# A change to a kernel

A Trainium2 kernel in raw Bass. Each change is traced through the code before it is run; then its result is given, and at the end why.

## The inputs

From the reference program:

~~~python
kernel_name = 'mk_seq_postln_d1_jaxref_r8_9094c1'
~~~

The reference program's inputs, by name, type and shape:

~~~text
L0_attn_x: float32 [2, 512, 512]
L0_attn_in_proj_w: float32 [18560, 512]
L0_attn_conv_w: float32 [10240, 1, 4]
L0_attn_conv_b: float32 [10240]
L0_attn_dt_bias: float32 [128]
L0_attn_A_log: float32 [128]
L0_attn_D: float32 [128]
L0_attn_norm_w: float32 [8192]
L0_attn_out_proj_w: float32 [512, 8192]
L0_ffn_lora_A: float32 [8, 16, 512]
L0_ffn_lora_B: float32 [8, 512, 16]
L0_ffn_W: float32 [512, 512]
L0_ffn_bias: float32 [512]
L0_ffn_lora_weights: float32 [8]
~~~

## The kernel

This version passes the check below. Parts that the changes do not touch are left out, as marked.

~~~python
import concourse.bass as bass
from concourse import mybir
from contextlib import ExitStack
F32 = mybir.dt.float32
F32R = mybir.dt.float32r
ALU = mybir.AluOpType
ACT = mybir.ActivationFunctionType
AX = mybir.AxisListType
P = 128
BATCH, SEQ, HID = 2, 512, 512
TOK = BATCH * SEQ
KC = HID // P
HEADS, HD, NST, GROUPS, TAPS = 128, 64, 128, 8, 4
INTER = HEADS * HD
CHUNKS = TOK // P
CPB = CHUNKS // BATCH
UNITS = 2 * GROUPS
UH = HEADS // UNITS
UT = UH * HD // P
GW = INTER // GROUPS
EPS = 1e-5
BLK = 32
BY_DVE = frozenset([(0, 3), (0, 5)])
BY_POOL = frozenset([(0, 4)])
TURNED = sorted(BY_DVE | BY_POOL)
HALVES = (slice(0, HID // 2), slice(HID // 2, HID))
TILE_GATE, TILE_HS, TILE_B, TILE_C, TILE_DT = 0, INTER // P, 2 * INTER // P, 2 * INTER // P + GROUPS, 2 * INTER // P + 2 * GROUPS
WORK = [
    [[("G1", 0, (1,)), ("G1", 1, (1,))], [("G1", 2, (1,)), ("G1", 3, (1,))], [("H", 0, (0, 1))], [("H", 1, (0, 1))],
     [("H", 2, (0, 1))], [("H", 3, (0, 1))], [("G0", 0, (0,)), ("G0", 1, (0,))], [("G0", 2, (0,)), ("G0", 3, (0,))]],
    [[("G1", 0, (1,)), ("G1", 1, (1,))], [("G1", 2, (1,)), ("G1", 3, (1,)), ("B", 0, (0, 1))],
     [("C", 0, (0, 1))], [("H", 0, (0, 1))], [("H", 1, (0, 1))], [("H", 2, (0, 1)), ("G0", 0, (0,))],
     [("H", 3, (0, 1)), ("G0", 1, (0,))], [("G0", 2, (0,)), ("G0", 3, (0,))]],
]
FIRST = [("DT", 0, (0, 1)), ("B", 0, (0, 1)), ("G0", 0, (0,)), ("C", 0, (0, 1)), ("G0", 1, (0,)), ("H", 0, (0, 1)),
         ("H", 1, (0, 1)), ("H", 2, (0, 1)), ("H", 3, (0, 1)), ("G0", 2, (0,)), ("G0", 3, (0,))]
class Tile:
    def __init__(self, kind, j, batches, n, item, e):
        self.kind, self.j, self.batches, self.n, self.item, self.e = kind, j, batches, n, item, e
def _tiles(work, e):
    out, n, item = [], 0, 0
    for step_e, chunk, (kind, j, batches) in work:
        out.append((step_e, chunk, Tile(kind, j, batches, n, item, step_e)))
        n, item = n + 1, item + len(batches)
    return out, n, item
_pro, PRE_TILES, PRE_ITEMS = _tiles([(1, 7, w) for w in FIRST], 1)
PROLOGUE = [t for _, _, t in _pro]
_all, GRP_TILES, GRP_ITEMS = _tiles([(e, c, w) for e in range(2) for c in range(8) for w in WORK[e][c]], 0)
STEP_TILES = [[[t for te, tc, t in _all if (te, tc) == (e, c)] for c in range(8)] for e in range(2)]
LOOP_TILES = [t for _, _, t in _all]
BANKS = 3
assert PRE_ITEMS % BANKS == 0 and GRP_ITEMS % BANKS == 0 and GRP_TILES % 2 == 0
WO_LOADS = {STEP_TILES[0][4][0].n: (0, 1, (0, 1, 2, 3)), STEP_TILES[1][4][0].n: (1, 0, (0, 1)), 2: (0, 0, (2, 3))}
def wait(eng, sem, value):
    if not (isinstance(value, int) and value <= 0):
        eng.wait_ge(sem, value)
def bcast(ap, at, n):
    dims = [list(d) for d in ap.ap]
    return bass.AP(tensor=ap.tensor, offset=ap.offset, ap=dims[:at] + [[0, n]] + dims[at:])
def mixer_ffn_kernel(nc, x_t, x_tok, w_t, unit_chan, group_chan, dt_bias, a_log, wo_t,
                     ffn_w, lora_a, lora_b, lora_w, ffn_bias, eye, upper, out):
    ctx = ExitStack()
    with ctx:
        def sb(name, shape, dt=F32):
            return ctx.enter_context(nc.sbuf_tensor(name, shape, dt))
        def sem(name):
            return ctx.enter_context(nc.semaphore(name))
        def pair(name):
            return [sem(f"{name}{i}") for i in range(2)]
        acum_d = nc.dram_tensor("acum_d", (CHUNKS, HEADS, P), F32, kind="Internal").ap()
        eacum_d = nc.dram_tensor("eacum_d", (CHUNKS, 2, HEADS // 2, P), F32, kind="Internal").ap()
        elast_d = nc.dram_tensor("elast_d", (HEADS, CHUNKS), F32, kind="Internal").ap()
        turned_d = nc.dram_tensor("turned_d", (2, UT, BLK, UT * P), F32, kind="Internal").ap()
        tok_d = nc.dram_tensor("tok_d", (P, UNITS, 3 * CHUNKS * UH), F32, kind="Internal").ap()
# ... lines 75 to 78 left out
        c_new = sb("c_new", [P, TOK])
# ... lines 80 to 122 left out
        proj = [ctx.enter_context(nc.psum_tensor(f"proj{i}", [P, SEQ], F32)) for i in range(BANKS)]
        p_hid = ctx.enter_context(nc.psum_tensor("p_hid", [P, UH, HD], F32))
        p_yd = ctx.enter_context(nc.psum_tensor("p_yd", [P, UT, P], F32))
        p_st = ctx.enter_context(nc.psum_tensor("p_st", [P, 512], F32))
        p_out = ctx.enter_context(nc.psum_tensor("p_out", [P, HID], F32))
        p_misc = ctx.enter_context(nc.psum_tensor("p_misc", [P, 512], F32))
# ... lines 129 to 133 left out
        w_hi_ready, w_lo_ready = sem("w_hi_ready"), sem("w_lo_ready")
        wo_hi_ready, wo_lo_ready = sem("wo_hi_ready"), sem("wo_lo_ready")
        proj_ready = sem("proj_ready")
        proj_free = [sem(f"proj_free{i}") for i in range(BANKS)]
        tap3_done, tap2_done, tap1_done = sem("tap3_done"), sem("tap2_done"), sem("tap1_done")
        hs_ready, b_ready, c_ready = sem("hs_ready"), sem("b_ready"), sem("c_ready")
        hid_ready, xdt_ready, xd_ready = sem("hid_ready"), sem("xdt_ready"), sem("xd_ready")
        blocks_turned, blocks_stored, x_here, dt_blk_ready = sem("blocks_turned"), sem("blocks_stored"), sem("x_here"), sem("dt_blk_ready")
# ... lines 142 to 172 left out
        G = GROUPS - 1
        FFN_BANK = lambda t: proj[1 + t % 2][:]
        LAST_BANKS = (FFN_BANK(CHUNKS - 1), p_hid[:].rearrange("p a b -> p (a b)"))
        block = ctx.enter_context(nc.Block())
        def step(g, e, c):
            return g * 16 + (8 * e + c)
        def carried(g, e, c):
            return g * 12 + (6 * e + 3 * (c // CPB) + c % CPB)
        def updates(g, e, c):
            return g * 12 + (6 * e + 3 * (c // CPB) + min(c % CPB + 1, 3))
        def bslot(c):
            return c - c // CPB
        def decays(g, e, c):
            return g * 8 + (4 * e + 2 * (c // CPB) + min(c % CPB, 2))
        def after(e, c):
            return (0, e, c + 1) if c < 7 else ((0, 1, 0) if e == 0 else (1, 0, 0))
        def ahead(e, c, n):
            k = 8 * e + c + n
            return k // 16, k % 16 // 8, k % 8
        def dslot(c):
            return 0 if c % 2 else 1 + c // 2 % 2
        def decay_round(g, e, c):
            return 8 * g + (4 * e + c // 2 + 1) if c % 2 else 4 * g + (2 * e + c // 4 + 1)
        def turn_n(g, e, c):
            return g * len(TURNED) + (TURNED.index((e, c)) + 1)
        def hid_n(g, e, c):
            return g * (16 - len(TURNED)) + sum(1 for k in range(8 * e + c + 1) if (k // 8, k % 8) not in TURNED)
        def turn_at(g, e, c, last):
            o, te, tc = ahead(e, c, 2)
            return (g + o, te, tc) if (te, tc) in TURNED and not (last and o) else None
        def tile_n(g, t):
            return t.n if g is None else g * GRP_TILES + (PRE_TILES + t.n)
        def item_n(g, t, i):
            return t.item + i if g is None else g * GRP_ITEMS + (PRE_ITEMS + t.item + i)
        def bank(t, i):
            return (t.item + i) % BANKS
        def bank_use(g, t, i):
            k = (t.item + i) // BANKS + 1
            return k if g is None else g * (GRP_ITEMS // BANKS) + (PRE_ITEMS // BANKS + k)
        def conv_n(g, t, i):
            if g is None:
                return sum(2 for s in PROLOGUE if s.kind in "BCH" and s.n < t.n) + i + 1
            before = sum(2 for s in LOOP_TILES if s.kind in "BCH" and s.n < t.n)
            return g * (2 * (2 * UT + 2)) + (2 * (UT + 2) + before + i + 1)
        def unit_of(g, t):
            if g is None:
                return 0
            return 2 * g + (t.e if t.kind == "G1" else t.e + 1)
        def uslot_of(t):
            return t.e if t.kind == "G1" else 1 - t.e
        def wslot(g, t):
            return (t.n if g is None else PRE_TILES + t.n) % 2
        def tiles_of(e, c, last):
            return [t for t in STEP_TILES[e][c] if not (last and e == 1 and t.kind != "G1")]
        def split_after(e, c, i, last):
            n = STEP_TILES[e][c][i].n + 2
            off, t = divmod(n, GRP_TILES)
            t = LOOP_TILES[t]
            if last and (off or (t.e == 1 and t.kind != "G1")):
                return None
            return off, t
        def groups(body):
            for g in range(GROUPS):
                body(g, g == GROUPS - 1)
        def raw_round(g, t):
            return t.n // 2 + 1 if g is None else g * (GRP_TILES // 2) + ((PRE_TILES + t.n) // 2 + 1)
        def wo_src(j):
            return wo_raw[:, j, :] if j < 2 else c_new[:, (j - 2) * HID:(j - 1) * HID]
        def chan_count(g, t):
            if g is None:
                return 16
            return 48 * g + (32 if t.e == 0 else 80)
        def free_w(eng, g, t):
            seq = PROLOGUE if g is None else LOOP_TILES
            k = t.n - 2
            if k >= 0:
                eng.wait_ge(proj_ready, item_n(g, seq[k], len(seq[k].batches) - 1) + 1)
            elif g is not None:
                if g == 0:
                    p = PROLOGUE[k]
                    eng.wait_ge(proj_ready, item_n(None, p, len(p.batches) - 1) + 1)
                else:
                    p = LOOP_TILES[k]
                    eng.wait_ge(proj_ready, item_n(g - 1, p, len(p.batches) - 1) + 1)
        def load_unit(q, u, slot):
            q.dma_start(tok[:, slot].rearrange("p a b c -> p (a b c)"),
                         tok_d[:, bass.ds(u, 1), :].rearrange("p o n -> p (o n)")).then_inc(unit_loaded[slot], 16)
            load_elast(q, u, slot)
        def load_elast(q, u, slot):
            src = elast_d[bass.ds(u * UH, UH), :].rearrange("a b -> (a b)")
            q.dma_start(elast[:, slot].rearrange("p a b -> p (a b)"),
                         bass.AP(tensor=src.tensor, offset=src.offset, ap=[[0, P], [1, UH * CHUNKS]])).then_inc(unit_loaded[slot], 16)
        def load_channels(q, u, slot):
            q.dma_start(uch[:, slot, :], unit_chan[bass.ds(u, 1)].rearrange("o p n -> p (o n)")).then_inc(unit_loaded[slot], 16)
        def load_group(q, g):
            q.dma_start(gch[:].rearrange("p a b -> p (a b)"),
                         group_chan[bass.ds(g, 1)].rearrange("o p n -> p (o n)")).then_inc(group_loaded, 16)
        def load_decay(q, g, e, c):
            wait(q, yd_ready, step(g, e, c) - (1 if c % 2 else 3))
            src = acum_d[c, (2 * g + e) * UH:(2 * g + e + 1) * UH, :]
            q.dma_start(decay[:, dslot(c)].rearrange("p a b -> p (a b)"),
                        bass.AP(tensor=src.tensor, offset=src.offset, ap=[[0, P], [1, UH * P]])).then_inc(decay_loaded[dslot(c)], 16)
        def load_eac(q, g, e, c):
            wait(q, dh_ready, 0 if step(g, e, c) == 1 else step(g, e, c))
            for h2 in range(2):
                src = eacum_d[c, h2, (2 * g + e) * UT:(2 * g + e + 1) * UT, :]
                q.dma_start(eac[h2 * HD:(h2 + 1) * HD].rearrange("p a b -> p (a b)"),
                             bass.AP(tensor=src.tensor, offset=src.offset,
                                     ap=[[0, HD], [1, UT * P]])).then_inc(eac_loaded, 16)
        @block.sync
        def _(sp):
            def store_blocks(g, e, c):
                n = turn_n(g, e, c)
                sp.wait_ge(blocks_turned, n)
                wait(sp, x_here, 64 * (n - 2))
                sp.dma_start(turned_d[n % 2].rearrange("i a n -> (i a) n"),
                             x_blk[:].rearrange("p q j b -> p (q j b)")).then_inc(blocks_stored, 16)
            def load_blocks(g, e, c):
                n = turn_n(g, e, c)
                sp.wait_ge(blocks_stored, 16 * n)
                wait(sp, x_here, 64 * (n - 1))
                wait(sp, xdt_ready, step(g, e, c) - 1)
                for q in range(UT):
                    sp.dma_start(x_tok_sb[q * BLK:(q + 1) * BLK, n % 2].rearrange("a i j b -> a i (j b)"),
                                 turned_d[n % 2, :, :, q * P:(q + 1) * P].rearrange("i a n -> a i n")).then_inc(x_here, 16)
            def load_w(g, t):
                n = tile_n(g, t) - 1
                if g is None and t.n < 2:
                    n = 0
                wait(sp, w_hi_ready, n)
                wait(sp, w_lo_ready, n)
                sp.dma_start(raw[:, wslot(g, t), :], w_src(g, t)).then_inc(raw_loaded[wslot(g, t)], 16)
            def load_wo(g, e, j):
                n = (2 * g + (e - 1)) * UT + (j + 1)
                wait(sp, wo_hi_ready, n)
                wait(sp, wo_lo_ready, n)
                sp.dma_start(wo_src(j), wo_t[bass.ds((2 * g + e) * UT + j, 1)].rearrange("o p n -> p (o n)")
                             ).then_inc(wo_loaded[j], 16)
            def w_src(g, t):
                if t.kind == "DT":
                    at = TILE_DT
                elif t.kind in "BC":
                    at = {"B": TILE_B, "C": TILE_C}[t.kind] + (0 if g is None else g + 1)
                else:
                    at = (TILE_HS if t.kind == "H" else TILE_GATE) + unit_of(g, t) * UT + t.j
                return w_t[bass.ds(at, 1)].rearrange("o p n -> p (o n)")
            load_w(None, PROLOGUE[0])
            for b in range(BATCH):
                for k in range(KC):
                    sp.dma_start(x_raw[:, k, b * SEQ:(b + 1) * SEQ], x_t[:, k, b * SEQ:(b + 1) * SEQ]).then_inc(x_loaded[b][k], 16)
                if b == 0:
                    load_w(None, PROLOGUE[1])
            for t in PROLOGUE[2:9]:
                load_w(None, t)
            sp.wait_ge(scanned, 2)
            sp.dma_start(acum_d.rearrange("c h l -> h c l"), sc[2].rearrange("h (c l) -> h c l", c=CHUNKS)).then_inc(acum_stored, 16)
# ... lines 329 to 334 left out
            load_decay(sp, 0, 0, 0)
            load_w(None, PROLOGUE[9])
            load_decay(sp, 0, 0, 1)
            load_w(None, PROLOGUE[10])
            sp.wait_ge(eacum_stored, 48)
            load_eac(sp, 0, 0, 1)
            for slot in range(2):
                sp.wait_ge(unit_loaded[slot], 16)
                load_elast(sp, slot, slot)
            load_w(0, LOOP_TILES[0])
            sp.wait_ge(c_ready, 2)
            for j in range(UT):
                load_wo(0, 0, j)
            sp.wait_ge(tok_laid, 4)
            sp.wait_ge(dt_laid, 1)
            sp.dma_start(tok_d.rearrange("p u n -> p (u n)"),
                         tok_all.rearrange("p u q c h -> p (u q c h)")).then_inc(toks_stored, 16)
            load_w(0, LOOP_TILES[1])
            load_decay(sp, 0, 0, 2)
            def load_tile(g, t, last):
                if last and t.e == 1 and t.kind != "G1":
                    return
                load_w(g, t)
                if t.n in WO_LOADS:
                    off, we, js = WO_LOADS[t.n]
                    if not (last and off) and (g + off, we) != (0, 0):
                        for j in js:
                            load_wo(g + off, we, j)
            load_tile(0, LOOP_TILES[2], False)
            load_tile(0, LOOP_TILES[3], False)
            sp.wait_ge(toks_stored, 16)
            sp.wait_ge(tok_here, 1)
            def body(g, last):
                for e in range(2):
                    for c in range(8):
                        o1, e1, c1 = ahead(e, c, 1)
                        if c1 % CPB and not (last and o1) and (g, e, c) != (0, 0, 0):
                            load_eac(sp, g + o1, e1, c1)
                        od, ed, cd = ahead(e, c, 2 if c % 2 else 4)
                        if not (last and od):
                            load_decay(sp, g + od, ed, cd)
                        turned = turn_at(g, e, c, last)
                        if turned:
                            store_blocks(*turned)
                        tiles = tiles_of(e, c, last)
                        for i, t in enumerate(tiles):
                            off, n = divmod(t.n + 4, GRP_TILES)
                            if not (last and off):
                                load_tile(g + off, LOOP_TILES[n], last)
                            if i == 0 and turned:
                                load_blocks(*turned)
                        if not tiles and turned:
                            load_blocks(*turned)
                        if g == 0 and e == 0:
                            sp.dma_start(acc[:, c, :], x_tok[:, c, :]).then_inc(acc_loaded, 16)
                        if c == 7 and not last:
                            load_channels(sp, 2 * g + (e + 2), e)
                            load_unit(sp, 2 * g + (e + 2), e)
                        if e == 0 and c == 4 and not last:
                            load_group(sp, g + 1)
                        if last and (e, c) == (0, 7):
                            for dst, src in ((ffn_w_sb, ffn_w), (lora_a_sb, lora_a), (lora_b_sb, lora_b),
                                             (bias_sb, bass.AP(tensor=ffn_bias.tensor, offset=0, ap=[[0, P], [1, HID]])),
                                             (lw[:], lora_w)):
                                sp.dma_start(dst, src).then_inc(ffn_loaded, 16)
            groups(body)
            for t in range(CHUNKS):
                if t < CHUNKS - 1:
                    sp.wait_ge(normed, t + 1)
                else:
                    sp.wait_ge(last_normed, 1)
                sp.dma_start(out[t], acc[:, t, :]).then_inc(stored, 16)
            sp.wait_ge(stored, 16 * CHUNKS)
        @block.tensor
        def _(pe):
            def project(g, t):
                n = tile_n(g, t)
                ws = wslot(g, t)
                pe.wait_ge(w_hi_ready, n + 1)
                pe.wait_ge(w_lo_ready, n + 1)
                for i, b in enumerate(t.batches):
                    dst = proj[bank(t, i)]
                    wait(pe, proj_free[bank(t, i)], bank_use(g, t, i) - 1)
                    cols = slice(b * SEQ, (b + 1) * SEQ)
                    for k in range(KC):
                        if t.kind == "DT":
                            pe.wait_ge(x_lo_ready, KC * i + k + 1)
                        nc.tensor.matmul(dst[:], w_hi[:, ws, k, :], x_hi[:, k, cols], start=(k == 0), stop=False)
                        nc.tensor.matmul(dst[:], w_hi[:, ws, k, :], x_lo[:, k, cols], start=False, stop=False)
                        mm = nc.tensor.matmul(dst[:], w_lo[:, ws, k, :], x_hi[:, k, cols], start=False, stop=(k == KC - 1))
                    mm.then_inc(proj_ready, 1)
            def front(g, e, c):
                u = 2 * g + e
                if (e, c) not in TURNED:
                    wait(pe, xdt_ready, step(g, e, c))
                    if c == 0 or c == CPB:
                        pe.wait_ge(hs_ready, 8 * u + (8 if c else 7 if u else 4))
                    for j in range(UT):
# ... lines 433 to 435 left out
                if e == 0:
                    if c % CPB == 0:
                        pe.wait_ge(b_ready, 2 * g + 2)
                        pe.wait_ge(c_ready, 2 * g + 2)
                    wait(pe, cb_taken, 8 * g + c)
                    wait(pe, var_taken, 8 * g - 2 + min(c, 2))
# ... lines 442 to 468 left out
            def carried_out(g, e, c):
                pe.wait_ge(state_ready, updates(g, e, c - 1))
                for j in range(UT):
                    mm = nc.tensor.matmul(p_st[:, j * P:(j + 1) * P],
                                          state[:, 2 * j:2 * j + 2, :].rearrange("p a b -> p (a b)"),
                                          cT[:, c * P:(c + 1) * P], start=True, stop=True)
                mm.then_inc(yoff_ready, 1)
            def norm_sum(g, c, last):
                pe.wait_ge(sqs_ready, step(g, 1, c) + 1)
                pe.wait_ge(cb_taken, 8 * g + (8 if c < 6 or last else c + 3))
                wait(pe, var_taken, 8 * g + c)
                if last:
                    nc.tensor.matmul(p_misc[:, 2 * P:2 * P + 1], sqs[:, c, :], ones[:], start=True, stop=False)
                mm = nc.tensor.matmul(p_misc[:, 2 * P:2 * P + 1], last_sqs(c) if last else sqs[:, c, :], ones[:], start=not last, stop=True)
                mm.then_inc(var_ready, 1)
            def to_tokens(n, src):
                banks = [p_hid[:].rearrange("p a b -> p (a b)"), p_yd[:].rearrange("p a b -> p (a b)")]
                for h in range(2):
                    if n == 2:
                        pe.wait_ge(dt_turned, h + 1)
                    else:
                        wait(pe, tok_laid, n + h - 3)
                    for i in range(4):
                        mm = nc.tensor.transpose(banks[h][:, i * P:(i + 1) * P], src[:, (4 * h + i) * P:(4 * h + i + 1) * P], ident[:])
                    mm.then_inc(pe_pre, 1)
# ... lines 494 to 498 left out
                        if tile.kind == "G1" and tile.e == 1:
# ... lines 500 to 503 left out
            def turn(t):
                pe.wait_ge(centred, t + 1)
                wait(pe, yt_copied, t)
                for k in range(KC):
                    mm = nc.tensor.transpose(proj[0][:, k * P:(k + 1) * P], acc[:, t, k * P:(k + 1) * P], ident[:])
                mm.then_inc(ln_turned, 1)
            def ffn(t, between=None):
                pe.wait_ge(w_folded, KC)
                wait(pe, ffn_sum, t - 1)
                pe.wait_ge(yt_copied, t + 1)
                for k in range(KC):
                    if k == 2 and between is not None:
                        turn(between)
                    mm = nc.tensor.matmul(FFN_BANK(t), yT(t)[:, k, :], ffn_w_sb[:, k, :], start=(k == 0), stop=(k == KC - 1))
                mm.then_inc(ffn_out, 1)
            def last_ffn():
                t = CHUNKS - 1
                wait(pe, ffn_sum, t - 1)
                pe.wait_ge(yt_copied, t + 1)
                for bank_of, cols in zip(LAST_BANKS, HALVES):
                    for k in range(KC):
                        mm = nc.tensor.matmul(bank_of[:, cols], yT(t)[:, k, :], ffn_w_sb[:, k, cols], start=(k == 0), stop=(k == KC - 1))
                    mm.then_inc(ffn_out, 1)
            def running_sums():
                for h, psum in enumerate((p_st, p_out)):
                    pe.wait_ge(dt_turned, h + 1)
                    for i in range(4):
                        c = 4 * h + i
                        mm = nc.tensor.matmul(psum[:, i * P:(i + 1) * P], sc[1][:, c * P:(c + 1) * P], tri[:], start=True, stop=True)
                    mm.then_inc(summed, 1)
# ... lines 534 to 624 left out
        def _(act):
            def split_hi(g, t):
                s = wslot(g, t)
                act.wait_ge(raw_loaded[s], 16 * raw_round(g, t))
                free_w(act, g, t)
                nc.scalar.activation(w_hi[:, s].rearrange("p a b -> p (a b)"), raw[:, s, :], ACT.Copy).then_inc(w_hi_ready, 1)
            def drain_proj(g, t, items=(0, 1)):
                for i, b in enumerate(t.batches):
                    if i not in items:
                        continue
                    act.wait_ge(proj_ready, item_n(g, t, i) + 1)
                    src = proj[bank(t, i)][:]
                    u, us = unit_of(g, t), uslot_of(t)
                    cols = slice(b * SEQ, (b + 1) * SEQ)
                    if t.kind in ("G0", "G1"):
                        wait(act, gated, 8 * u if t.kind == "G1" else 8 * u - 4)
                        nc.scalar.activation(gate[:, b, t.j, :], src, ACT.Silu).then_inc(proj_free[bank(t, i)], 1)
                        continue
                    if t.kind == "H":
                        wait(act, gated, 8 * u - 8)
                        dst, w, bias = hs[:, us, t.j, cols], conv_w(us, t.j, 3), conv_w(us, t.j, 4)
                        act.wait_ge(unit_loaded[us], chan_count(g, t))
                    else:
                        k = "BC".index(t.kind)
                        if t.kind == "C":
                            wait(act, c_ready, 0 if g is None else 2 * g + 2)
                            wait(act, wo_lo_ready, 0 if g is None else (2 * g + 2) * UT)
                        dst, w, bias = (bT, c_new)[k][:, cols], gch[:, k, 3:4], gch[:, k, 4:5]
                        act.wait_ge(group_loaded, 16 if g is None else 16 * g + 32)
                    nc.scalar.activation(dst, src, ACT.Identity, scale=w, bias=bias).then_inc(tap3_done, 1)
            def silus(g, tiles, items=(0, 1)):
                for t in tiles:
                    for i, b in enumerate(t.batches):
# ... lines 658 to 666 left out
                        else:
                            nc.scalar.activation(cT[:, cols], c_new[:, cols], ACT.Silu).then_inc(c_ready, 1)
            def lookahead(g, e, c, i, last):
                nxt = split_after(e, c, i, last)
                if nxt:
                    split_hi(g + nxt[0], nxt[1])
            def wo_split_hi(g, e, js):
                for j in js:
                    act.wait_ge(wo_loaded[j], 32 * g + 16 * (e + 1))
                    wait(act, out_ready, step(g, e, 0))
                    nc.scalar.activation(wo_hi[:, j, :], wo_src(j), ACT.Identity,
                                         scale=norm_w(e, j)).then_inc(wo_hi_ready, 1)
            def centre(t):
                act.wait_ge(mean_ready, t + 1)
                nc.scalar.activation(acc[:, t, :], acc[:, t, :], ACT.Identity, bias=minus_mean[:, 0, t:t + 1]).then_inc(centred, 1)
            def normalize(t):
                act.wait_ge(shift_ready, t + 1)
                nc.scalar.activation(acc[:, t, :], acc[:, t, :], ACT.Identity, scale=rstd[:, 1, t:t + 1],
                                     bias=shift[:, t:t + 1]).then_inc(normed, 1)
            def copy_turned(t):
                act.wait_ge(ln_turned, t + 1)
                wait(act, ffn_out, t - 1)
                nc.scalar.activation(yT(t), proj[0][:].rearrange("p (k l) -> p k l", k=KC),
                                     ACT.Copy).then_inc(yt_copied, 1)
            def last_skip(c):
                act.wait_ge(hs_ready, 16 * G + 16)
                for j in range(UT):
                    ins = nc.scalar.activation(dh[:, j, :], hs[:, 1, j, c * P:(c + 1) * P], ACT.Identity, scale=d_skip(1)[:, j:j + 1])
                ins.then_inc(dskip_done if c % CPB else dh_ready, 1)
            def gaps(g, e, c):
                act.wait_ge(decay_loaded[dslot(c)], 16 * decay_round(g, e, c))
                if c == 0 and not (2 * g + e == 0):
                    act.wait_ge(unit_loaded[e], 48 * g + 32)
                for h in range(UH):
                    ins = nc.scalar.activation(decay[:, dslot(c), h, :], decay[:, dslot(c), h, :], ACT.Relu, scale=-1.0,
                                               bias=tok[:, e, 0, c, h:h + 1])
                ins.then_inc(gap_ready, 1)
            def high_gated(s):
                wait(act, out_ready, s)
                nc.scalar.activation(g_hi[:].rearrange("p a b -> p (a b)"), y[:].rearrange("p a b -> p (a b)"),
                                     ACT.Copy).then_inc(ghi_ready, 1)
            def save_half(g, c):
                act.wait_ge(out_ready, step(g, 0, c) + 1)
                wait(act, out_added, 8 * g - 7 + c)
                nc.scalar.activation(half[:, c, :], p_out[:], ACT.Copy).then_inc(half_saved, 1)
            def exps(c):
                nc.scalar.activation(decay[:, dslot(c)], decay[:, dslot(c)], ACT.Exp, scale=-1.0).then_inc(exp_ready, 1)
            def lay_tokens(n, q):
                banks = [p_hid[:].rearrange("p a b -> p (a b)"), p_yd[:].rearrange("p a b -> p (a b)")]
                for h in range(2):
                    act.wait_ge(pe_pre, 2 * n + h + 1)
                    nc.scalar.activation(tok_all[:, :, q, 4 * h:4 * h + 4, :].rearrange("p u c h -> p c u h"),
                                         banks[h].rearrange("p (c u h) -> p c u h", c=4, u=UNITS),
                                         ACT.Copy).then_inc(tok_laid, 1)
# ... lines 721 to 774 left out
            drain_proj(None, PROLOGUE[8], (0,))
            silus(None, PROLOGUE[5:9], (0,))
            drain_proj(None, PROLOGUE[8], (1,))
            drain_proj(None, PROLOGUE[9])
            act.wait_ge(gap_ready, 1)
            exps(0)
            gaps(0, 0, 1)
            act.wait_ge(gap_ready, 2)
            exps(1)
            act.wait_ge(w_lo_ready, PRE_TILES + 1)
            split_hi(0, LOOP_TILES[1])
            drain_proj(None, PROLOGUE[10])
            def body(g, last):
                for e in range(2):
                    for c in range(8):
                        s = step(g, e, c)
                        off, ne, ncn = after(e, c)
                        tiles = tiles_of(e, c, last)
                        if e == 1 and c == 7 and not last:
                            act.wait_ge(yoff_ready, carried(g, 1, 7))
                            silus(g, [t for t in LOOP_TILES if t.kind == "C"])
                        if tiles:
                            drain_proj(g, tiles[0])
# ... lines 798 to 812 left out
                        else:
# ... lines 814 to 816 left out
                            if not (last and o2):
                                exps(c2)
                        late = c == 1 or (last and e == 1)
                        if (g, e, c) == (0, 0, 0):
                            lookahead(g, e, c, 1, last)
# ... lines 822 to 839 left out
                        silus(g, [t for t in tiles if t.kind == "H"])
                        if (e, c) == (1, 2) and not last:
                            silus(g, [t for t in LOOP_TILES if t.kind == "B"])
                        if last and e == 1 and c >= 3:
                            copy_turned(c - 3)
# ... lines 845 to 863 left out
            normalize(4)
            centre(7)
            copy_turned(7)
            normalize(5)
            normalize(6)
        @block.gpsimd
        def _(pool):
            def split_lo(g, t):
                s = wslot(g, t)
                pool.wait_ge(w_hi_ready, tile_n(g, t) + 1)
                nc.gpsimd.tensor_tensor(w_lo[:, s].rearrange("p a b -> p (a b)"), raw[:, s, :],
                                        w_hi[:, s].rearrange("p a b -> p (a b)").bitcast(F32), ALU.subtract).then_inc(w_lo_ready, 1)
            def split_both(g, t):
                s = wslot(g, t)
                pool.wait_ge(raw_loaded[s], 16 * raw_round(g, t))
                free_w(pool, g, t)
                nc.gpsimd.tensor_copy(w_hi[:, s].rearrange("p a b -> p (a b)"), raw[:, s, :]).then_inc(w_hi_ready, 1)
                split_lo(g, t)
            def lay_dt(u):
                g, e = u // 2, u % 2
                if g:
                    pool.wait_ge(unit_loaded[e], 48 * g + 32)
                wait(pool, xdt_ready, 8 * u)
                for r in range(2):
                    nc.gpsimd.tensor_copy(dt_blk[:, :, r::2, :], tok[:, e, 1].rearrange("p c (j q) -> p c q j", j=UT)).then_inc(dt_blk_ready, 1)
            def scale_tokens(g, e, c):
                pool.wait_ge(x_here, 64 * turn_n(g, e, c))
                pool.wait_ge(yd_ready, step(g, e, c))
                pool.wait_ge(dt_blk_ready, 2 * (2 * g + e + 1))
                nc.gpsimd.tensor_tensor(xdt[:].rearrange("p h d -> p (h d)").rearrange("p (j i b) -> p i j b", j=UT, i=UT),
                                        x_tok_sb[:, turn_n(g, e, c) % 2], bcast(dt_blk[:, c], 3, BLK), ALU.mult).then_inc(xdt_ready, 1)
            def decay_hidden(g, e, c):
                if c % CPB == CPB - 1:
                    return
                pool.wait_ge(xdt_ready, step(g, e, c) + 1)
                wait(pool, st_ready, updates(g, e, c) - 1)
                n = updates(g, e, c)
                nc.gpsimd.tensor_tensor(xd[:], xdt[:], bcast(tok[:, e, 2, c, :], 2, HD), ALU.mult).then_inc(xd_scaled, 1)
                pool.wait_ge(xd_scaled, n)
                nc.gpsimd.tensor_copy(xd_hi[:], xd[:]).then_inc(xdhi_ready, 1)
                pool.wait_ge(xdhi_ready, n)
                nc.gpsimd.tensor_tensor(xd_lo[:], xd[:], xd_hi[:].bitcast(F32), ALU.subtract).then_inc(xd_ready, 1)
            def skip(g, e, c):
                if c == 0 or c == CPB:
                    u = 2 * g + e
                    pool.wait_ge(hs_ready, 8 * u + (8 if c else 7 if u else 4))
                nc.gpsimd.tensor_tensor(dh[:], hs[:, e, :, c * P:(c + 1) * P], bcast(d_skip(e), 2, P), ALU.mult
                                        ).then_inc(dskip_done if c % CPB else dh_ready, 1)
            nc.gpsimd.memset(ones[:], 1.0)
            nc.gpsimd.memset(minus_half[:], -0.5).then_inc(pool_pre, 1)
            pool.wait_ge(pool_pre, 1)
            for t in PROLOGUE[:6]:
                split_both(None, t)
            pool.wait_ge(dt_turned, 2)
            nc.gpsimd.tensor_copy(tok_all[:, :, 1, :, :].rearrange("p u c h -> p c u h"),
                                  sc[1].rearrange("p (c u h) -> p c u h", c=CHUNKS, u=UNITS)).then_inc(dt_laid, 1)
            for t in PROLOGUE[6:]:
                split_both(None, t)
            split_both(0, LOOP_TILES[0])
            skip(0, 0, 0)
            pool.wait_ge(tok_here, 1)
            lay_dt(0)
            decay_hidden(0, 0, 0)
            split_lo(0, LOOP_TILES[1])
            pool.wait_ge(unit_loaded[0], 32)
            def body(g, last):
                for e in range(2):
                    for c in range(8):
                        s = step(g, e, c)
                        off, ne, ncn = after(e, c)
                        if c % CPB:
                            pool.wait_ge(dskip_done, carried(g, e, c))
                            pool.wait_ge(yoff_scaled, carried(g, e, c))
                            nc.gpsimd.tensor_tensor(dh[:], dh[:], eac[:], ALU.add).then_inc(dh_ready, 1)
                        if c % CPB in (1, 2):
                            pool.wait_ge(yoff_ready, carried(g, e, c))
                            pool.wait_ge(state_ready, updates(g, e, c) - 1)
                            nc.gpsimd.tensor_tensor(state[:], state[:], bcast(elast[:, e, :, c], 2, HD), ALU.mult).then_inc(state_decayed, 1)
                        if last and e == 1 and c >= 3:
                            rstd_of(0, c - 3)
                        tiles = tiles_of(e, c, last)
                        for i, t in enumerate(tiles):
                            nxt = split_after(e, c, i, last)
                            if nxt:
                                split_lo(g + nxt[0], nxt[1])
                            if i == 0 and (g, e, c) == (0, 0, 0):
                                decay_hidden(0, 0, 1)
                            elif (g, e, c) == (0, 0, 0):
                                gate_y(0, 0, 0)
                                skip(0, 0, 1)
                            elif i == 0:
                                if (ne, ncn) in BY_POOL:
                                    scale_tokens(g + off, ne, ncn)
                                gate_y(g, e, c)
                                lagged_rms(g, e, c)
                                if not (last and off):
                                    if not (last and e == 1 and c > 0):
                                        skip(g + off, ne, ncn)
                                    decay_hidden(g + off, ne, ncn)
                        if not tiles:
                            if (ne, ncn) in BY_POOL:
                                scale_tokens(g + off, ne, ncn)
                            if c == 7:
                                lagged_rms(g, e, c)
                            gate_y(g, e, c)
                            if c < 7:
                                lagged_rms(g, e, c)
                            if not (last and off):
                                decay_hidden(g + off, ne, ncn)
                                if not (last and e == 1 and c > 0):
                                    skip(g + off, ne, ncn)
                        if c == 7 and not (last and off):
                            lay_dt(2 * g + e + 1)
                        if last and e == 1 and c >= 5:
                            rstd_of(1, c - 5)
                            shift_of(c - 5)
            def gate_y(g, e, c):
                pool.wait_ge(y_ready, step(g, e, c) + 1)
                if c == CPB:
                    for t in [t for t in LOOP_TILES if t.kind == "G1" and t.e == e]:
                        pool.wait_ge(proj_free[bank(t, 0)], bank_use(g, t, 0))
                elif c == 0:
                    tiles = [t for t in LOOP_TILES if t.kind == "G0" and t.e == 1 - e]
                    gg = g if e else g - 1
                    if g == 0 and e == 0:
                        gg, tiles = None, [t for t in PROLOGUE if t.kind == "G0"]
                    for t in tiles:
                        pool.wait_ge(proj_free[bank(t, 0)], bank_use(gg, t, 0))
                nc.gpsimd.tensor_tensor(y[:], y[:], gate[:, c // CPB, :, (c % CPB) * P:(c % CPB + 1) * P],
                                        ALU.mult).then_inc(gated, 1)
            def inv_rms(g, c):
                pool.wait_ge(var_taken, 8 * g + c + 1)
                nc.gpsimd.tensor_tensor(rs[:, c:c + 1], var[:, c:c + 1], minus_half[:], ALU.pow).then_inc(rs_ready, 1)
            def lagged_rms(g, e, c):
                if e == 1 and c > 1:
                    inv_rms(g, c - 2)
                elif e == 0 and c < 2 and not (g == 0):
                    inv_rms(g - 1, 6 + c)
            def rstd_of(w, t):
                pool.wait_ge(ln_stats[w], t + 1)
                nc.gpsimd.tensor_tensor(rstd[:, w, t:t + 1], var_eps[:, w, t:t + 1], minus_half[:], ALU.pow).then_inc(ln_rstd[w], 1)
            def shift_of(t):
                pool.wait_ge(ln_rstd[1], t + 1)
                nc.gpsimd.tensor_tensor(shift[:, t:t + 1], minus_mean[:, 1, t:t + 1], rstd[:, 1, t:t + 1], ALU.mult).then_inc(shift_ready, 1)
            groups(body)
# ... lines 1009 to 1036 left out
            def conv(g, t):
                for i in range(len(t.batches)):
                    for shift in (1, 2, 3):
                        tap(g, t, i, shift)
# ... lines 1041 to 1062 left out
            def turn_blocks(g, e, c):
                u = 2 * g + e
                wait(dve, blocks_stored, 16 * (turn_n(g, e, c) - 1))
                dve.wait_ge(hs_ready, 8 * u + (8 if c >= CPB else 7 if u else 4))
                nc.vector.transpose(x_blk[:], hs[:, e, :, c * P:(c + 1) * P].rearrange("p j (q a) -> p q j a", q=UT)
                                    ).then_inc(blocks_turned, 1)
            def mix(g, e, c):
                dve.wait_ge(exp_ready, step(g, e, c) + 1)
                dve.wait_ge(cb_taken, 8 * g + (c + 1 if e == 0 else 8))
                nc.vector.tensor_tensor(decay[:, dslot(c)], decay[:, dslot(c)], bcast(cb[:, c, :], 1, UH), ALU.mult).then_inc(mix_ready, 1)
            def add_out(g, c):
                dve.wait_ge(out_ready, step(g, 1, c) + 1)
                dve.wait_ge(half_saved, 8 * g + c + 1)
                nc.vector.tensor_tensor(half[:, c, :], half[:, c, :], p_out[:], ALU.add).then_inc(out_summed, 1)
            def take_var(g, c):
                dve.wait_ge(var_ready, 8 * g + c + 1)
                wait(dve, rs_ready, 8 * g + c)
                nc.vector.tensor_scalar(var[:, c:c + 1], p_misc[:, 2 * P:2 * P + 1], 1.0 / GW, EPS, ALU.mult, ALU.add).then_inc(var_taken, 1)
            def wo_split_lo(g, e, js):
                for j in js:
                    dve.wait_ge(wo_hi_ready, (2 * g + e) * UT + (j + 1))
                    nc.vector.scalar_tensor_tensor(out=wo_lo[:, j, :], in0=wo_src(j), scalar=norm_w(e, j),
                                                   in1=wo_hi[:, j, :].bitcast(F32), op0=ALU.mult, op1=ALU.subtract).then_inc(wo_lo_ready, 1)
            def low_gated(s):
                dve.wait_ge(ghi_ready, s + 1)
                nc.vector.tensor_tensor(g_lo[:].rearrange("p a b -> p (a b)"), y[:].rearrange("p a b -> p (a b)"),
                                        g_hi[:].rearrange("p a b -> p (a b)").bitcast(F32), ALU.subtract).then_inc(glo_ready, 1)
            def scale_off(g, e, c):
                dve.wait_ge(yoff_ready, carried(g, e, c))
                dve.wait_ge(eac_loaded, 32 * carried(g, e, c))
                nc.vector.tensor_tensor(eac[:], p_st[:].rearrange("p (a b) -> p a b", a=UT), eac[:],
                                        ALU.mult).then_inc(yoff_scaled, 1)
            def add_normed(g, c):
                dve.wait_ge(rs_ready, 8 * g + c + 1)
                dve.wait_ge(out_summed, 8 * g + c + 1)
                wait(dve, out_added, 8 * g + c)
                nc.vector.scalar_tensor_tensor(out=acc[:, c, :], in0=half[:, c, :], scalar=rs[:, c:c + 1], in1=acc[:, c, :],
                                               op0=ALU.mult, op1=ALU.add).then_inc(out_added, 1)
            def ln_stats_1(w, t):
                if w == 0:
                    dve.wait_ge(out_added, 8 * G + t + 1)
                else:
                    dve.wait_ge(ffn_sum, t + 1)
                nc.vector.bn_stats(stats[:, w, :], acc[:, t, :]).then_inc(bn_done[w], 1)
            def ln_stats_2(w, t):
                dve.wait_ge(bn_done[w], 2 * t + 1)
                nc.vector.bn_aggr(mv[:, w, :], stats[:, w, :]).then_inc(bn_done[w], 1)
            def ln_stats_3(w, t):
                dve.wait_ge(bn_done[w], 2 * t + 2)
                mean = nc.vector.tensor_scalar(minus_mean[:, w, t:t + 1], mv[:, w, 0:1], -1.0, None, ALU.mult)
                if w == 0:
                    mean.then_inc(mean_ready, 1)
                nc.vector.tensor_scalar(var_eps[:, w, t:t + 1], mv[:, w, 1:2], EPS, None, ALU.add).then_inc(ln_stats[w], 1)
            def ln_begin(w, t):
                ln_stats_1(w, t)
                ln_stats_2(w, t)
                ln_stats_3(w, t)
            def add_ffn(t):
                dve.wait_ge(ffn_out, t + 1)
                dve.wait_ge(ln_rstd[0], t + 1)
                nc.vector.scalar_tensor_tensor(out=acc[:, t, :], in0=FFN_BANK(t), scalar=rstd[:, 0, t:t + 1], in1=bias_sb,
                                               op0=ALU.mult, op1=ALU.add).then_inc(ffn_sum, 1)
            def fold_weight(k):
                dve.wait_ge(lora_ready, k + 1)
                nc.vector.tensor_tensor(ffn_w_sb[:, k, :], ffn_w_sb[:, k, :], FFN_BANK(k), ALU.add).then_inc(w_folded, 1)
            count = [0]
            def chain(ins):
                count[0] += 1
                ins.then_inc(dve_pre, 1)
                dve.wait_ge(dve_pre, count[0])
            pre_taps = iter([(t, i, shift) for t in PROLOGUE if t.kind in "BCH" for i in range(BATCH) for shift in (1, 2, 3)])
            def taps(n):
                for _ in range(n):
                    tap(None, *next(pre_taps))
# ... lines 1137 to 1307 left out
def kernel(L0_attn_x, L0_attn_in_proj_w, L0_attn_conv_w, L0_attn_conv_b, L0_attn_dt_bias, L0_attn_A_log, L0_attn_D,
# ... lines 1309 to 1312 left out
    def lay(a):
        return np.ascontiguousarray(np.asarray(a))
# ... lines 1315 to 1340 left out
    ins = [nc.dram_tensor(k, a.shape, mybir.dt.from_np(a.dtype), kind="ExternalInput").ap() for k, a in arrays.items()]
    out = nc.dram_tensor("out", (CHUNKS, P, HID), F32, kind="ExternalOutput").ap()
# ... lines 1343 to 1346 left out
~~~

## The check

Each version is built for the chip and then run in the instruction-level simulator with its race detector on. The run must end, and the outputs must be finite and agree with the reference within bounds. A version can fail by a data race, a semaphore race, a deadlock, NaN or inf, wrong values, a read of memory that it has not written, or a refusal by the build. The simulator fills memory that was never written with NaN and refuses most reads of bytes that still belong to an earlier tile.

## Change 1, to the kernel above

~~~diff
--- before.py
+++ after.py
@@ -20,36 +20,39 @@
 GW = INTER // GROUPS
 EPS = 1e-5
 BLK = 32
-BY_DVE = frozenset([(0, 3), (0, 5)])
-BY_POOL = frozenset([(0, 4)])
+BY_DVE = frozenset([(0, 2), (0, 3), (0, 5), (1, 1)])
+BY_POOL = frozenset([(0, 4), (0, 6)])
 TURNED = sorted(BY_DVE | BY_POOL)
 HALVES = (slice(0, HID // 2), slice(HID // 2, HID))
 TILE_GATE, TILE_HS, TILE_B, TILE_C, TILE_DT = 0, INTER // P, 2 * INTER // P, 2 * INTER // P + GROUPS, 2 * INTER // P + 2 * GROUPS
 WORK = [
-    [[("G1", 0, (1,)), ("G1", 1, (1,))], [("G1", 2, (1,)), ("G1", 3, (1,))], [("H", 0, (0, 1))], [("H", 1, (0, 1))],
+    [[("G1", 2, (1,)), ("G1", 3, (1,))], [("G1", 0, (1,)), ("G1", 1, (1,))], [("H", 0, (0, 1))], [("H", 1, (0, 1))],
      [("H", 2, (0, 1))], [("H", 3, (0, 1))], [("G0", 0, (0,)), ("G0", 1, (0,))], [("G0", 2, (0,)), ("G0", 3, (0,))]],
-    [[("G1", 0, (1,)), ("G1", 1, (1,))], [("G1", 2, (1,)), ("G1", 3, (1,)), ("B", 0, (0, 1))],
+    [[("G1", 2, (1,)), ("G1", 3, (1,))], [("G1", 0, (1,)), ("G1", 1, (1,)), ("B", 0, (0, 1))],
      [("C", 0, (0, 1))], [("H", 0, (0, 1))], [("H", 1, (0, 1))], [("H", 2, (0, 1)), ("G0", 0, (0,))],
      [("H", 3, (0, 1)), ("G0", 1, (0,))], [("G0", 2, (0,)), ("G0", 3, (0,))]],
 ]
 FIRST = [("DT", 0, (0, 1)), ("B", 0, (0, 1)), ("G0", 0, (0,)), ("C", 0, (0, 1)), ("G0", 1, (0,)), ("H", 0, (0, 1)),
          ("H", 1, (0, 1)), ("H", 2, (0, 1)), ("H", 3, (0, 1)), ("G0", 2, (0,)), ("G0", 3, (0,))]
+KEPT = (2, 3)
 class Tile:
-    def __init__(self, kind, j, batches, n, item, e):
+    def __init__(self, kind, j, batches, n, item, e, w, kept):
         self.kind, self.j, self.batches, self.n, self.item, self.e = kind, j, batches, n, item, e
+        self.w, self.kept = w, kept
 def _tiles(work, e):
-    out, n, item = [], 0, 0
+    out, n, item, w = [], 0, 0, 0
     for step_e, chunk, (kind, j, batches) in work:
-        out.append((step_e, chunk, Tile(kind, j, batches, n, item, step_e)))
-        n, item = n + 1, item + len(batches)
-    return out, n, item
-_pro, PRE_TILES, PRE_ITEMS = _tiles([(1, 7, w) for w in FIRST], 1)
+        kept = kind == "G1" and j in KEPT
+        out.append((step_e, chunk, Tile(kind, j, batches, n, item, step_e, w - len(KEPT) + KEPT.index(j) if kept else w, kept)))
+        n, item, w = n + 1, item + len(batches), w + (not kept)
+    return out, n, item, w
+_pro, PRE_TILES, PRE_ITEMS, PRE_W = _tiles([(1, 7, w) for w in FIRST], 1)
 PROLOGUE = [t for _, _, t in _pro]
-_all, GRP_TILES, GRP_ITEMS = _tiles([(e, c, w) for e in range(2) for c in range(8) for w in WORK[e][c]], 0)
+_all, GRP_TILES, GRP_ITEMS, GRP_W = _tiles([(e, c, w) for e in range(2) for c in range(8) for w in WORK[e][c]], 0)
 STEP_TILES = [[[t for te, tc, t in _all if (te, tc) == (e, c)] for c in range(8)] for e in range(2)]
 LOOP_TILES = [t for _, _, t in _all]
 BANKS = 3
-assert PRE_ITEMS % BANKS == 0 and GRP_ITEMS % BANKS == 0 and GRP_TILES % 2 == 0
+assert PRE_ITEMS % BANKS == 0 and GRP_ITEMS % BANKS == 0 and GRP_W % 2 == 0
 WO_LOADS = {STEP_TILES[0][4][0].n: (0, 1, (0, 1, 2, 3)), STEP_TILES[1][4][0].n: (1, 0, (0, 1)), 2: (0, 0, (2, 3))}
 def wait(eng, sem, value):
     if not (isinstance(value, int) and value <= 0):
@@ -200,8 +203,8 @@
         def turn_at(g, e, c, last):
             o, te, tc = ahead(e, c, 2)
             return (g + o, te, tc) if (te, tc) in TURNED and not (last and o) else None
-        def tile_n(g, t):
-            return t.n if g is None else g * GRP_TILES + (PRE_TILES + t.n)
+        def weight_n(g, t):
+            return t.w if g is None else g * GRP_W + (PRE_W + t.w)
         def item_n(g, t, i):
             return t.item + i if g is None else g * GRP_ITEMS + (PRE_ITEMS + t.item + i)
         def bank(t, i):
@@ -221,21 +224,21 @@
         def uslot_of(t):
             return t.e if t.kind == "G1" else 1 - t.e
         def wslot(g, t):
-            return (t.n if g is None else PRE_TILES + t.n) % 2
+            return (t.w if g is None else PRE_W + t.w) % 2
         def tiles_of(e, c, last):
             return [t for t in STEP_TILES[e][c] if not (last and e == 1 and t.kind != "G1")]
         def split_after(e, c, i, last):
             n = STEP_TILES[e][c][i].n + 2
             off, t = divmod(n, GRP_TILES)
             t = LOOP_TILES[t]
-            if last and (off or (t.e == 1 and t.kind != "G1")):
+            if t.kept or (last and (off or (t.e == 1 and t.kind != "G1"))):
                 return None
             return off, t
         def groups(body):
             for g in range(GROUPS):
                 body(g, g == GROUPS - 1)
         def raw_round(g, t):
-            return t.n // 2 + 1 if g is None else g * (GRP_TILES // 2) + ((PRE_TILES + t.n) // 2 + 1)
+            return t.w // 2 + 1 if g is None else g * (GRP_W // 2) + ((PRE_W + t.w) // 2 + 1)
         def wo_src(j):
             return wo_raw[:, j, :] if j < 2 else c_new[:, (j - 2) * HID:(j - 1) * HID]
         def chan_count(g, t):
@@ -296,7 +299,7 @@
                     sp.dma_start(x_tok_sb[q * BLK:(q + 1) * BLK, n % 2].rearrange("a i j b -> a i (j b)"),
                                  turned_d[n % 2, :, :, q * P:(q + 1) * P].rearrange("i a n -> a i n")).then_inc(x_here, 16)
             def load_w(g, t):
-                n = tile_n(g, t) - 1
+                n = weight_n(g, t) - 1
                 if g is None and t.n < 2:
                     n = 0
                 wait(sp, w_hi_ready, n)
@@ -306,6 +309,8 @@
                 n = (2 * g + (e - 1)) * UT + (j + 1)
                 wait(sp, wo_hi_ready, n)
                 wait(sp, wo_lo_ready, n)
+                if e == 0 and j > 1:
+                    sp.wait_ge(c_ready, 2 * g + 2)
                 sp.dma_start(wo_src(j), wo_t[bass.ds((2 * g + e) * UT + j, 1)].rearrange("o p n -> p (o n)")
                              ).then_inc(wo_loaded[j], 16)
             def w_src(g, t):
@@ -341,20 +346,18 @@
             for slot in range(2):
                 sp.wait_ge(unit_loaded[slot], 16)
                 load_elast(sp, slot, slot)
-            load_w(0, LOOP_TILES[0])
-            sp.wait_ge(c_ready, 2)
             for j in range(UT):
                 load_wo(0, 0, j)
             sp.wait_ge(tok_laid, 4)
             sp.wait_ge(dt_laid, 1)
             sp.dma_start(tok_d.rearrange("p u n -> p (u n)"),
                          tok_all.rearrange("p u q c h -> p (u q c h)")).then_inc(toks_stored, 16)
-            load_w(0, LOOP_TILES[1])
             load_decay(sp, 0, 0, 2)
             def load_tile(g, t, last):
                 if last and t.e == 1 and t.kind != "G1":
                     return
-                load_w(g, t)
+                if not t.kept:
+                    load_w(g, t)
                 if t.n in WO_LOADS:
                     off, we, js = WO_LOADS[t.n]
                     if not (last and off) and (g + off, we) != (0, 0):
@@ -408,7 +411,7 @@
         @block.tensor
         def _(pe):
             def project(g, t):
-                n = tile_n(g, t)
+                n = weight_n(g, t)
                 ws = wslot(g, t)
                 pe.wait_ge(w_hi_ready, n + 1)
                 pe.wait_ge(w_lo_ready, n + 1)
@@ -781,8 +784,6 @@
             gaps(0, 0, 1)
             act.wait_ge(gap_ready, 2)
             exps(1)
-            act.wait_ge(w_lo_ready, PRE_TILES + 1)
-            split_hi(0, LOOP_TILES[1])
             drain_proj(None, PROLOGUE[10])
             def body(g, last):
                 for e in range(2):
@@ -870,7 +871,7 @@
         def _(pool):
             def split_lo(g, t):
                 s = wslot(g, t)
-                pool.wait_ge(w_hi_ready, tile_n(g, t) + 1)
+                pool.wait_ge(w_hi_ready, weight_n(g, t) + 1)
                 nc.gpsimd.tensor_tensor(w_lo[:, s].rearrange("p a b -> p (a b)"), raw[:, s, :],
                                         w_hi[:, s].rearrange("p a b -> p (a b)").bitcast(F32), ALU.subtract).then_inc(w_lo_ready, 1)
             def split_both(g, t):
@@ -919,12 +920,10 @@
                                   sc[1].rearrange("p (c u h) -> p c u h", c=CHUNKS, u=UNITS)).then_inc(dt_laid, 1)
             for t in PROLOGUE[6:]:
                 split_both(None, t)
-            split_both(0, LOOP_TILES[0])
             skip(0, 0, 0)
             pool.wait_ge(tok_here, 1)
             lay_dt(0)
             decay_hidden(0, 0, 0)
-            split_lo(0, LOOP_TILES[1])
             pool.wait_ge(unit_loaded[0], 32)
             def body(g, last):
                 for e in range(2):
~~~

### Trace

1. Hunks in order.
 - `BY_DVE` gains (0,2) and (1,1), and `BY_POOL` gains (0,6). This touches `x_blk`, `turned_d`, `x_tok_sb` and `blocks_turned/blocks_stored/x_here/xdt_ready`.
 - `WORK` puts G1 j=2,3 before j=0,1.
 - `Tile` gains `w` and `kept`. `GRP_W` and `PRE_W` replace tile counts in `weight_n`, `wslot` and `raw_round`.
 - `split_after` returns None for kept tiles.
 - `load_wo` gains a `c_ready` wait for e=0, j>1.
 - The SP prologue drops two `load_w` calls and one `c_ready` wait. `load_tile` skips the load of a kept tile.
 - PE `project` uses `weight_n`.
 - ACT drops a `w_lo_ready` wait and one split. Pool drops `split_both` and `split_lo` of tiles 0 and 1.

2. Numbering. The prologue has 11 tiles and 18 items, so PRE_W=11. The loop has 12+14=26 tiles and 36 items. Four are kept, so GRP_W=22, which is even. 18 and 36 divide by 3, so the assert holds.
 - e=0, n: w is G1_2 0:-2, G1_3 1:-1, G1_0 2:0, G1_1 3:1, H 4..7:2..5, G0 8..11:6..9.
 - e=1 is G1_2 12:8, G1_3 13:9, G1_0 14:10, G1_1 15:11, B 16:12, C 17:13, then 18..25:14..21.

3. Do the kept tiles find the right weights? LOOP_TILES[0] has index 11-2=9, slot 1. PROLOGUE[9] is G0_2, index 9, slot 1, unit 0. Tile 12 has w=8, the index of tile 10 (G0_2 of unit 2g+1), and G1 at e=1 is also unit 2g+1. Tile 0 of group g+1 has index 22(g+1)+9, which equals 22g+11+20, tile 24 (unit 2g+2). All match in j and unit. In the last group, tiles 10 and 11 are still run at e=0.

4. Can a kept slot be overwritten before its second use? `free_w` still waits for tile n-2. Tile 2 (index 11, slot 1) waits for tile 0 (slot 1), tile 3 for tile 1, tile 14 for tile 12, tile 15 for tile 13. Elsewhere w and n advance together. Tiles with n<2 are never split, so the `k < 0` branch is not met in the loop. `proj_ready` in `free_w` closes it.

5. Is every non-kept tile split once, in order? `split_after` maps n to n+2: 0..9 give 2..11, 10 and 11 give kept 12 and 13, 12..23 give 14..25, and 24 and 25 give kept tiles. In the last group 14 and 15 give absent tiles. Loads use n+4: 8 and 9 give 12 and 13 (no weight load), 22 and 23 give 0 and 1 of the next group (likewise), 24 and 25 give 2 and 3. Tiles 2 and 3 of group 0 come before the loop. Each index is loaded and split once.

6. Raw slots. `load_w` waits for both counts at index-1, so index-2 has been split from that slot. For tile 2 that is 10, and for tile 3 it is 11. `raw_round` for index 11 is 6: the sixth load of slot 1 after 1,3,5,7,9. For group 1, tile 2: index 33, 11+5+1=17, and 33//2+1=17. Consistent.

7. Does `w_hi_ready` have unordered producers, now that ACT's `wait_ge(w_lo_ready, PRE_TILES + 1)` is gone? Pool makes increments 1..11. ACT's first split is tile 2; `free_w` needs tile 0's projection, which follows PROLOGUE[10], whose `project` waited for 11 on both semaphores. ACT's increment 12 is therefore ordered after Pool's eleventh.

8. `c_new` reuse. `load_wo(g,0,2..3)` overwrites C. Formerly the stricter `load_w` of tile 2 waited for tile 0's split, behind the C silu on ACT. Now `sp.wait_ge(c_ready, 2 * g + 2)` does: two from the prologue plus two per earlier group. Could it hang at (1,7)? ACT's C silu needs `yoff_ready` of chunk 7, whose decay was requested at (1,5) and eac at (1,6), before this wait. Tile 24 and 25 weights were loaded in steps (1,4) and (1,5). No printed edge leads back to the blocked SP. At the start, j=0,1 skip the wait. They write `wo_raw`, whose declaration is left out.

9. Which other SP operations leaned on the old load waits? At c=7 `load_channels` and `load_unit` have no wait of their own, and tile 15 now waits only for tile 11's split instead of tile 13's. Question: can `uch` slot e be overwritten while `skip(g,e,7)` reads `d_skip(e)`? Pool issues that skip in step (e,6) under i==0, and tile 11's `split_lo` under i==1 afterwards. The Trainium skill's GPSIMD page says completion needs all eight cores, and its TensorE page calls the queue strict FIFO per Q7, so that `w_lo_ready` count covers the skip. For e=1, tile 3 waits for tile 25's split, also at i==1 of (1,6). Covered.

10. Other readers of slot e. `gaps(e,7)` and the token scaling for chunk 7 precede `yd_ready` of step 7, which `load_decay(…,1)` awaits (step-1, that is 8 for g=0, e=0). `elast` is last read at c=6, before the skip. `decay_hidden` at c=6 is earlier. `norm_w(1,j)` reads are covered by `load_wo`'s `wo_hi/lo_ready` waits; `norm_w(0,j)` by those in the load for e=1. H convolutions in unit e use slot 1-e. This closes.

11. Turned steps: (0,2..6) and (1,1), six per group, n=6g+1..6g+6. The store waits for `x_here` 64*(n-2), so the `turned_d` slot has been reloaded from. The load waits for `xdt_ready` step-1. The turned step two back is at most step-2, so its `x_tok_sb` slot has been consumed even for consecutive steps. `x_blk` is guarded by `blocks_stored` 16*(n-1).

12. Ordering of `hs`. (0,2) in group 0 needs `hs_ready` 4, the four batch-0 halves. (1,1) needs 8u+7; H3 was handled at (0,5), the turn is made in step (0,7). PE now omits transposes for (0,4..6), losing the c==CPB `hs_ready` wait, yet at (0,7) it waits for `xdt_ready` 7, made by Pool from blocks that DVE turned after `hs_ready` 8u+8. Ordered.

13. Pool at (0,5) calls `scale_tokens` for (0,6). It needs `x_here` from SP step (0,4), where the load waits for `xdt_ready` 5, that is, chunk 4, scaled by Pool at (0,3). `yd_ready` 6 needs chunk 5 by DVE. No cycle. `xdt` against `decay_hidden(0,5)`: its `xd_scaled` wait precedes on Pool. `lay_dt` waits for `xdt_ready` 8u before replacing `dt_blk`, so (1,1) is safe, and its data came from `lay_dt(2g+1)` at (0,7).

14. First trip: SP at (0,0,0) now waits for DVE's turn of (0,2); the DVE body and the declarations of `x_blk` and `x_tok_sb` are left out, so placement and aliasing stay open. `toks_stored` is awaited before the loop.

15. Gate order: G1 drains wait for `gated` 8u, and `gate_y` at c==4 waits for all four G1 tiles, so the reordering is harmless.

16. Forecast: the riskiest new access is the unguarded `load_channels` after weakened weight waits, closed by `w_lo_ready` of tile 11 or 25, behind the skip on Pool. No printed line fails. The remaining doubt is unseen aliasing and DVE placement.

Verdict before the run: it passes the check (chance of passing: 79 in 100).

### Result

The version passed the check. It also gave the right result on a Trainium2 chip.

## Why change 1 passed

A near version failed with a data race:

~~~text
RaceCondition: Single-core race (core 0)
WRITE(c_new) without proper synchronization with prior op READ(c_new) which is Activation instruction #340, but this WRITE is only synchronized with Activation instructions through #332. The current op is SDMA packets on HWDGE queue of SP (qSPDynamicHW) engines 0,1,2,3,4,5,6,7,8,9,10,11,12,13,14,15 (#144 on engine 0).
Prior Instruction I-12149 : ACT Activation wait:S[proj_free1]>=14 out=[dt.float32@cT_set:[[1024, 128], [1, 512]]] in=[dt.float32@c_new_set:[[1024, 128], [1, 512]], 0, 1, 0] func=ActivationFunctionType.Silu  update:S[c_ready]++1
[cut]
~~~

From that version to this one:

~~~diff
--- before.py
+++ after.py
@@ -310,4 +310,6 @@
                 wait(sp, wo_hi_ready, n)
                 wait(sp, wo_lo_ready, n)
+                if e == 0 and j > 1:
+                    sp.wait_ge(c_ready, 2 * g + 2)
                 sp.dma_start(wo_src(j), wo_t[bass.ds((2 * g + e) * UT + j, 1)].rearrange("o p n -> p (o n)")
                              ).then_inc(wo_loaded[j], 16)
@@ -345,5 +347,4 @@
                 sp.wait_ge(unit_loaded[slot], 16)
                 load_elast(sp, slot, slot)
-            sp.wait_ge(c_ready, 2)
             for j in range(UT):
                 load_wo(0, 0, j)
~~~

The fragile place is `c_new`, which holds both the C projection and the `wo` weights for j=2,3. From group 1 on, `WO_LOADS` ties the e=0 loads of j=2,3 to tile 2. In the old kernel, `load_w` for tile 2 of group 1 waited until tile 0 was split. ACT issues that split in step (1,7), after the C silus that read `c_new`.

Now tile 0 is kept. Tile 2 of group 1 has index 11+22+0=33, so its load waits for count 32, which ends with tile 24. That split is issued in step (1,6), before the silus. The weight wait therefore no longer covers them.

The near version shows this: an SP DMA writes `c_new` against an ACT Silu that reads it and increments `c_ready`. Its `proj_free1` wait of 14 matches C batch 0 of group 0: item 22, bank 1, use 6+8. The write is likely `load_wo(1, 0, 2)`, whose destination is `c_new[:, 0:HID]`.

`sp.wait_ge(c_ready, 2 * g + 2)` asks for 4 here: two prologue silus and two of group 0. Inside `load_wo` it also covers the start, with 2. The deciding rule comes from the code and the message: a DMA that reuses a buffer must be ordered after every earlier read of it, here by a wait for the last reader. The version also passed on the chip; the near version on a chip is not run.

The trace in hindsight. The forecast was right, and step 8 decided it: it found that the old protection was tile 0's split and that `c_ready` replaces it. Step 16 named `load_channels` as the riskiest access; the near run points to `c_new`.

Step 8 is false in "Tile 24 and 25 weights were loaded in steps (1,4) and (1,5)": tiles 20 and 21 trigger both, in (1,5). Step 12 is false in "PE now omits transposes for (0,4..6), losing the c==CPB `hs_ready` wait": (0,4) and (0,5) were already turned; the new ones are (0,2), (0,6) and (1,1).

Step 14 left DVE placement and aliasing open because those lines are left out; the result shows no fault there.

To carry over. When a change removes or renumbers loads whose semaphore waits also gated a later DMA in the same queue, recompute which instruction the new count reaches and check that it still follows the last reader of the DMA's destination.
